# A change to a kernel

A Trainium2 kernel in raw Bass. Each change is traced through the code before it is run; then its result is given, and at the end why.

## The inputs

From the reference program:

~~~python
kernel_name = 'mk_gnn_preln_d1_gnn_r32_f0fe2a'
~~~

The reference program's inputs, by name, type and shape:

~~~text
x: float32 [50000, 160]
src: int32 [25000]
dst: int32 [25000]
edge_attr_32: float32 [25000, 32]
node_vec1: float32 [50000, 1]
L0_gnn_W1: float32 [64, 8, 64]
L0_gnn_W2: float32 [32, 8, 64]
L0_gnn_W3: float32 [64, 8, 32]
L0_gnn_W4: float32 [32, 8, 32]
L0_gnn_Wm: float32 [160, 160]
L0_gnn_bm: float32 [160]
L0_gnn_Wu: float32 [320, 160]
L0_gnn_bu: float32 [160]
~~~

## The kernel

This version passes the check below. Lines that stand in the diff are not repeated here, as marked.

~~~python
import numpy as np
import concourse.bass as bass
from concourse import mybir
from contextlib import ExitStack
N_NODES, N_EDGES = 50000, 25000
D, DE = 160, 32
MUL0, MUL1, MB = 64, 32, 8
P = 128
EPS = 1e-5
RPP = 8
GROUP = P * RPP
NG = -(-N_NODES // GROUP)
TAIL_ROWS = N_NODES - (NG - 1) * GROUP
TAIL_P = TAIL_ROWS // RPP
TAIL_A = TAIL_P // 16 * 16
XS = 4
TPC = 4
CHUNK = TPC * P
NC = -(-N_EDGES // CHUNK)
E_PAD = NC * CHUNK
PAIR = 2 * P
# ... lines 22 to 28 stand in the diff
C_S1 = 1.0 / np.sqrt(2.0) / np.sqrt(MUL0 * MB)
C_S2 = 1.0 / np.sqrt(2.0) / (np.sqrt(3.0) * np.sqrt(MUL1 * MB))
C_V1 = 1.0 / np.sqrt(2.0) / np.sqrt(MUL0 * MB)
C_V2 = 1.0 / np.sqrt(2.0) / np.sqrt(MUL1 * MB)
def gnn_program(nc, x, dst_cols, src_cols, src_rows, attr_t, w1, w2, w3, w4, wm_bm_t, wu_top_blocks,
                wu_bot, bu, eye, delta, select, places, spare, out, h_rows):
    f32, i32 = mybir.dt.float32, mybir.dt.int32
    ALU, ACT = mybir.AluOpType, mybir.ActivationFunctionType
    ctx = ExitStack()
    def sb(name, shape, dt=f32):
        return ctx.enter_context(nc.sbuf_tensor(name, shape, dt))
    def sem(name):
        return ctx.enter_context(nc.semaphore(name))
    with ctx:
        psum = ctx.enter_context(nc.psum_tensor("psum", [P, 8, 512], f32))
# ... lines 44 to 59 stand in the diff
        prod = [sb(f"prod{s}", [P, PROD]) for s in range(2)]
        p_s = [t[:, 0:PS].rearrange("p (n b e) -> p n b e", n=2, b=2) for t in prod]
        p_v = [t[:, AT_V:AT_Y].rearrange("p (i k b e) -> p i k b e", i=3, k=2, b=2) for t in prod]
        p_y = [t[:, AT_Y:PROD].rearrange("p (u i e) -> p u i e", u=2, i=3) for t in prod]
        x_sb = prod[1][:, 0:XS * RPP * D].rearrange("p (s r d) -> p s r d", s=XS, r=RPP)
        xb = prod[1][:, 5120:7680].rearrange("p (s r d) -> p s r d", s=2, r=RPP)
        hT = prod[1][:, 7680:8960].rearrange("p (h n) -> p h n", h=2)
        wut = prod[1][:, 8960:10240].rearrange("p (b d) -> p b d", b=8)
        hn = prod[0][:, 0:2560].rearrange("p (s h n) -> p s h n", s=2, h=2)
        y_sb = prod[0][:, AT_Y:AT_Y + 2560].rearrange("p (s r d) -> p s r d", s=2, r=RPP)
        bst = sb("bst", [P, RPP, 6])
        mv = sb("mv", [P, RPP, 2])
        std = sb("std", [P, RPP])
        r0, r1, r2 = sb("r0", [P, RPP]), sb("r1", [P, RPP]), sb("r2", [P, RPP])
        rstd = sb("rstd", [P, 2, RPP])
        nbias = sb("nbias", [P, 2, RPP])
        dst_all = sb("dst_all", [P, NC * TPC], i32)
        src_all = sb("src_all", [P, NC * TPC], i32)
        src_f, neg_src = sb("src_f", [P, NC * TPC]), sb("neg_src", [P, NC * TPC])
        to_spare = sb("to_spare", [P, NC * 2, 2])
        src_row = sb("src_row", [P, 2, CHUNK], i32)
        attr = sb("attr", [P, 2, 4, 2, CHUNK])
        xg = sb("xg", [P, NXG, TPC, D])
# ... lines 83 to 90 stand in the diff
        row_i = sb("row_i", [P, 2, TPC], i32)
        w_in, w_in2, idx_in, bu_in = sem("w_in"), sem("w_in2"), sem("idx_in"), sem("bu_in")
        prep, w_ready, wc_mm, wut_ready, xb_ready = (
            sem(n) for n in ("prep", "w_ready", "wc_mm", "wut_ready", "xb_ready"))
        x_in = [sem(f"x_in{s}") for s in range(XS)]
        y_out = [sem(f"y_out{s}") for s in range(2)]
        h_out = [sem(f"h_out{s}") for s in range(2)]
        stats_done, mv_ready, std_ready, rstd_step, norm_ready = (
            sem(n) for n in ("stats_done", "mv_ready", "std_ready", "rstd_step", "norm_ready"))
        h_ready, hT_full, hT_ready, out_full, y_ready = (
            sem(n) for n in ("h_ready", "hT_full", "hT_ready", "out_full", "y_ready"))
        src_in = [sem(f"src_in{s}") for s in range(2)]
        attr_in = [sem(f"attr_in{s}") for s in range(2)]
# ... lines 104 to 114 stand in the diff
            return dram[g * GROUP:(g + 1) * GROUP, :].rearrange("(p r) d -> p r d", r=RPP)
        def tail_of(dram, p0, p1):
            return dram[TB + p0 * RPP:TB + p1 * RPP, :].rearrange("(p r) d -> p r d", r=RPP)
        def arrivals(g, slots):
            return 16 * (g // slots + 1) + (16 if g == NG - 1 else 0)
        N_W, N_W2 = 2, 12
        @block.sync
        def _(sp):
            node_loads = [(ident[:], eye), (wut, wu_top_blocks)]
            edge_loads = [
                (deltas[:], delta), (sel[:], select), (place[:], places), (spare_row[:], spare),
                (w1_raw[:], w1), (w2_raw[:], w2), (w3_raw[:], w3), (w4_raw[:], w4),
                (wmT_a[:], wm_bm_t[0:P, :]), (wmT_b[:], wm_bm_t[P:D, :]),
                (wub_a[:], wu_bot[0:P, :]), (wub_b[:], wu_bot[P:D, :]),
            ]
            assert len(node_loads) == N_W and len(edge_loads) == N_W2
            sp.dma_start(x_sb[:, 0], rows_of(x, 0)).then_inc(x_in[0], 16)
            sp.dma_start(bu_all[:], bu.partition_broadcast(P)).then_inc(bu_in, 16)
            for dst, src in node_loads:
                sp.dma_start(dst, src).then_inc(w_in, 16)
            for g in range(1, XS):
                sp.dma_start(x_sb[:, g], rows_of(x, g)).then_inc(x_in[g], 16)
            for dst, src in edge_loads:
                sp.dma_start(dst, src).then_inc(w_in2, 16)
            sp.dma_start(dst_all[:], dst_cols).then_inc(idx_in, 16)
            sp.dma_start(src_all[:], src_cols).then_inc(idx_in, 16)
            def edge_load(k):
                s = k % 2
                if k >= 2:
# ... lines 144 to 152 stand in the diff
                if g < NG - 1:
                    sp.dma_start(x_sb[:, g % XS], rows_of(x, g)).then_inc(x_in[g % XS], 16)
                else:
                    sp.dma_start(x_sb[0:TAIL_A, g % XS], tail_of(x, 0, TAIL_A)).then_inc(x_in[g % XS], 16)
                    sp.dma_start(x_sb[TAIL_A:TAIL_P, g % XS], tail_of(x, TAIL_A, TAIL_P)).then_inc(x_in[g % XS], 16)
            def store(dram, g, tile, done):
                if g < NG - 1:
                    sp.dma_start(rows_of(dram, g), tile).then_inc(done, 16)
                else:
                    sp.dma_start(tail_of(dram, 0, TAIL_A), tile[0:TAIL_A]).then_inc(done, 16)
                    sp.dma_start(tail_of(dram, TAIL_A, TAIL_P), tile[TAIL_A:TAIL_P]).then_inc(done, 16)
            for g in range(NG):
                if g + XS < NG:
                    node_load(g + XS)
                sp.wait_ge(h_ready, 2 * g + 2)
                store(h_rows, g, hn[:, g % 2].rearrange("p h (r d) -> p (h r) d", d=D), h_out[g % 2])
                if g >= 1:
                    sp.wait_ge(y_ready, 4 * g)
                    store(out, g - 1, y_sb[:, (g - 1) % 2], y_out[(g - 1) % 2])
                if g == NG - 3:
                    edge_load(0)
                    edge_load(1)
            sp.wait_ge(y_ready, 4 * NG)
            store(out, NG - 1, y_sb[:, (NG - 1) % 2], y_out[(NG - 1) % 2])
            for k in range(2, NC):
                edge_load(k)
            sp.wait_ge(added, 16 * (2 + TPC * NC))
        @block.tensor
        def _(pe):
            pe.wait_ge(w_in, 16 * N_W)
            def transpose_half(n, s, half):
                pe.wait_ge(h_ready, n + 1)
                for b in range(5):
                    o = bank[half][:, b * P:b * P + P] if b < 4 else bank[2 + half][:, 0:P]
                    last = nc.tensor.transpose(o, hn[:, s, half, b * P:b * P + P], ident[:])
                last.then_inc(hT_full, 1)
            def update_half(n, half):
                pe.wait_ge(hT_ready, n + 1)
                for t in range(2):
                    if n >= 2:
                        pe.wait_ge(y_ready, 2 * n + t - 3)
                    o = bank[4 + 2 * half + t]
                    for pair in range(2):
                        r = 2 * pair + t
                        for u in range(2):
                            last = nc.tensor.matmul(
                                o[:, pair * D:pair * D + D], hT[:, half, (r + u) * P:(r + u) * P + P], wut[:, 2 * r + u],
                                start=(pair == 0 and u == 0), stop=(pair == 1 and u == 1), skip_group_check=True)
                    last.then_inc(out_full, 1)
            transpose_half(0, 0, 0)
            transpose_half(1, 0, 1)
            pe.wait_ge(wut_ready, 1)
            update_half(0, 0)
            for g in range(1, NG):
                transpose_half(2 * g, g % 2, 0)
                update_half(2 * g - 1, 1)
                transpose_half(2 * g + 1, g % 2, 1)
                update_half(2 * g, 0)
            update_half(2 * NG - 1, 1)
            def gathered(k):
# ... lines 213 to 283 stand in the diff
            combine_weights()
            pe.wait_ge(w_ready, 7)
            gathered(0)
            fill_s(0)
# ... lines 288 to 313 stand in the diff
                act.wait_ge(mv_ready, g + 1)
                nc.scalar.activation(std[:], mv[:, :, 1], ACT.Sqrt, bias=eps_ap[:]).then_inc(std_ready, 1)
            def node_norm(g, half):
                s = g % 2
                act.wait_ge(norm_ready, g + 1)
                if g >= 2:
                    act.wait_ge(h_out[s], 16 * (g // 2))
                for t in range(4 * half, 4 * half + 4):
                    at = D * (t % 4)
                    last = nc.scalar.activation(hn[:, s, half, at:at + D], x_sb[:, g % XS, t], ACT.Relu,
                                                bias=nbias[:, s, t:t + 1], scale=rstd[:, s, t:t + 1])
                last.then_inc(h_ready, 1)
            def node_evac(n, half):
                act.wait_ge(hT_full, n + 1)
                nc.scalar.activation(hT[:, half, 0:4 * P], bank[half], ACT.Copy)
                nc.scalar.activation(hT[:, half, 4 * P:5 * P], bank[2 + half][:, 0:P], ACT.Copy).then_inc(hT_ready, 1)
            act.wait_ge(prep, 1)
            nc.scalar.activation(warm[:], eps_ap[:], ACT.Sqrt)
            node_sqrt(0)
            node_norm(0, 0)
            node_sqrt(1)
            for g in range(NG):
                node_norm(g, 1)
                node_evac(2 * g, 0)
                if g + 1 < NG:
                    node_norm(g + 1, 0)
                node_evac(2 * g + 1, 1)
                if g + 2 < NG:
                    node_sqrt(g + 2)
                if g == 0:
                    act.wait_ge(w_in2, 16 * N_W2)
                    nc.scalar.activation(w1_sb[:], w1_raw[:], ACT.Copy, scale=float(C_S1)).then_inc(w_ready, 1)
                    nc.scalar.activation(w2_sb[:], w2_raw[:], ACT.Copy, scale=float(C_S2)).then_inc(w_ready, 1)
                    nc.scalar.activation(w3_sb[:], w3_raw[:], ACT.Copy, scale=float(C_V1)).then_inc(w_ready, 1)
                    nc.scalar.activation(w4_sb[:], w4_raw[:], ACT.Copy, scale=float(C_V2)).then_inc(w_ready, 1)
                if g == 1:
                    act.wait_ge(idx_in, 32)
                    nc.scalar.activation(src_f[:], src_all[:], ACT.Copy)
                    nc.scalar.activation(neg_src[:], src_all[:], ACT.Copy, scale=-1.0)
                    of_pair = src_all[:].rearrange("p (h t) -> p h t", t=2)
                    for t in range(2):
                        last = nc.scalar.activation(to_spare[:, :, t], of_pair[:, :, t], ACT.Identity, scale=-1.0,
                                                    bias=spare_row[:, t:t + 1])
                    last.then_inc(src_ready, 1)
            def equality(k):
                s = k % 2
                act.wait_ge(src_in[s], 16 * (k // 2 + 1))
                if k >= 1:
                    act.wait_ge(eq_ready, k)
                for u in range(TPC):
                    pair = src_row[:, s, u // 2 * PAIR:u // 2 * PAIR + PAIR]
                    last = nc.scalar.activation(apart[:, u], pair, ACT.Square, bias=neg_src[:, TPC * k + u:TPC * k + u + 1])
                last.then_inc(apart_ready, 1)
                act.wait_ge(apart_ready, k + 1)
                if k >= 2:
                    act.wait_ge(msg_full, 2 * (k - 1))
                nc.scalar.activation(equal[:, s], apart[:], ACT.Relu, scale=-1.0, bias=one[:]).then_inc(eq_ready, 1)
            def gathered_out(k):
# ... lines 372 to 378 stand in the diff
                nc.scalar.activation(raw_msg[:, 2 * half:2 * half + 2, 0:D],
                                     bank[6 + half][:, 0:2 * D].rearrange("p (t d) -> p t d", t=2),
                                     ACT.Copy).then_inc(raw_ready, 1)
            def msg_out(k, half):
                act.wait_ge(msg_full, 2 * k + half + 1)
                if k >= 2 and half == 0:
                    act.wait_ge(added, 16 * (2 + TPC * (k - 1)))
                nc.scalar.activation(msg[:, k % 2, 2 * half:2 * half + 2],
# ... lines 387 to 396 stand in the diff
                front, back = k < NC, k >= 1
# ... lines 398 to 419 stand in the diff
                for r in range(4):
                    ranges = [(32 * r, P)] if r != 1 else [(32, 64), (64, P)]
                    for a, b in ranges:
                        nc.vector.tensor_tensor(wut[a:b, 2 * r, a - 32 * r:b - 32 * r], wut[a:b, 2 * r, a - 32 * r:b - 32 * r],
                                                ident[a:b, a:b], ALU.add)
                    b, c0 = 32 * r + 32, P - 32 * r
                    last = nc.vector.tensor_tensor(wut[0:b, 2 * r + 1, c0:c0 + b], wut[0:b, 2 * r + 1, c0:c0 + b],
                                                   ident[0:b, 0:b], ALU.add)
                last.then_inc(wut_ready, 1)
            def node_stats(g):
                dve.wait_ge(x_in[g % XS], arrivals(g, XS))
                for t in range(RPP):
                    last = nc.vector.bn_stats(bst[:, t], x_sb[:, g % XS, t])
                last.then_inc(stats_done, 1)
                dve.wait_ge(stats_done, g + 1)
                for t in range(RPP):
                    last = nc.vector.bn_aggr(mv[:, t], bst[:, t])
                last.then_inc(mv_ready, 1)
            def node_newton(g):
                s, step = g % 2, 4 * g
                var, mean = mv[:, :, 1], mv[:, :, 0]
                dve.wait_ge(std_ready, g + 1)
                nc.vector.reciprocal(r0[:], std[:]).then_inc(rstd_step, 1)
                dve.wait_ge(rstd_step, step + 1)
                nc.vector.scalar_tensor_tensor(r1[:], var, EPS, r0[:], ALU.add, ALU.mult).then_inc(rstd_step, 1)
                dve.wait_ge(rstd_step, step + 2)
                nc.vector.scalar_tensor_tensor(r2[:], r1[:], -0.5, r0[:], ALU.mult, ALU.mult).then_inc(rstd_step, 1)
                dve.wait_ge(rstd_step, step + 3)
                nc.vector.scalar_tensor_tensor(rstd[:, s], r2[:], 1.5, r0[:], ALU.add, ALU.mult).then_inc(rstd_step, 1)
                dve.wait_ge(rstd_step, step + 4)
                nc.vector.scalar_tensor_tensor(nbias[:, s], mean, -1.0, rstd[:, s],
                                               ALU.mult, ALU.mult).then_inc(norm_ready, 1)
            def node_add(g, half):
                s = g % 2
                if half == 0:
                    dve.wait_ge(xb_ready, g + 1)
                    if g >= 2:
                        dve.wait_ge(y_out[s], 16 * (g // 2))
                for b in range(2 * half, 2 * half + 2):
                    dve.wait_ge(out_full, 4 * g + b + 1)
                    a0, a1 = 4 * (b // 2) + b % 2, 4 * (b // 2) + 4
                    nc.vector.tensor_tensor(
                        y_sb[:, s, a0:a1:2], bank[4 + b][:, 0:2 * D].rearrange("p (t d) -> p t d", t=2),
                        xb[:, s, a0:a1:2], ALU.add).then_inc(y_ready, 1)
            node_stats(0)
            node_newton(0)
            node_stats(1)
            node_newton(1)
            add_identity()
            node_stats(2)
            for g in range(NG):
                node_add(g, 0)
                if g + 2 < NG:
                    node_newton(g + 2)
                if g + 3 < NG:
                    node_stats(g + 3)
                node_add(g, 1)
            dve.wait_ge(w_in2, 16 * N_W2)
            nc.vector.tensor_copy(raw_msg[:, :, D:W], place[:, 0:4].rearrange("p (t c) -> p t c", t=2).unsqueeze(1)
                                  .broadcast_to([P, 2, 2, 2])).then_inc(place_ready, 1)
            def rows(k):
                s = k % 2
                dve.wait_ge(msg_ready, 2 * k + 2)
                found = msg[:, s].rearrange("p (h t) w -> p h (t w)", t=2)[:, :, D:2 * W:W + 1]
                nc.vector.scalar_tensor_tensor(shift[:, s].rearrange("p (h t) -> p h t", t=2), found, place[:, 4:5],
                                               to_spare[:, 2 * k:2 * k + 2], ALU.is_gt, ALU.mult).then_inc(row_step, 1)
                dve.wait_ge(row_step, k + 1)
                nc.vector.tensor_tensor(row_i[:, s], shift[:, s], src_f[:, TPC * k:TPC * k + TPC],
                                        ALU.add).then_inc(row_ready, 1)
            dve.wait_ge(y_out[0], arrivals(NG - 1, 2))
            dve.wait_ge(y_out[1], 16 * (NG // 2))
# ... lines 491 to 514 stand in the diff
            pool.wait_ge(prep, 1)
            for t in range(2):
                pool.dma_start(out[N_NODES + P * t:N_NODES + P * t + P, :], zero_rows[:]).then_inc(added, 16)
            def gather(k, t):
                nc.gpsimd.indirect_dma_start(
                    out=xg[:, k % NXG, t], out_offset=None, in_=h_rows,
                    in_offset=bass.IndirectOffsetOnAxis(ap=dst_all[:, TPC * k + t:TPC * k + t + 1], axis=0)
                ).then_inc(xg_in[k % NXG], 16)
            def scatter(k, t):
                nc.gpsimd.indirect_dma_start(
                    out=out, out_offset=bass.IndirectOffsetOnAxis(ap=row_i[:, k % 2, t:t + 1], axis=0),
                    in_=msg[:, k % 2, t, 0:D], in_offset=None, compute_op=ALU.add).then_inc(added, 16)
            pool.wait_ge(bu_in, 16)
            for g in range(NG):
                pool.wait_ge(x_in[g % XS], arrivals(g, XS))
                if g >= 2:
                    pool.wait_ge(y_ready, 4 * (g - 1))
                nc.gpsimd.tensor_tensor(xb[:, g % 2], x_sb[:, g % XS], bu_all[:].unsqueeze(1).broadcast_to([P, RPP, D]),
                                        ALU.add).then_inc(xb_ready, 1)
            pool.wait_ge(idx_in, 32)
            pool.wait_ge(h_out[0], arrivals(NG - 1, 2))
            pool.wait_ge(h_out[1], 16 * (NG // 2))
            for k in range(NXG):
                for t in range(TPC):
                    gather(k, t)
            pool.wait_ge(y_out[0], arrivals(NG - 1, 2))
            pool.wait_ge(y_out[1], 16 * (NG // 2))
            for k in range(NC):
                ahead = k + NXG
                for half in range(2):
                    if half == 0:
                        pool.wait_ge(row_ready, k + 1)
                    pool.wait_ge(added, 16 * (2 + TPC * k + 2 * half))
                    scatter(k, 2 * half)
                    scatter(k, 2 * half + 1)
                    if ahead < NC:
                        if half == 0:
                            pool.wait_ge(t_full, 2 * k + 2)
                        gather(ahead, 2 * half)
                        gather(ahead, 2 * half + 1)
def kernel(**inputs):
    import numpy as _np
    import concourse.bacc as _bacc
    from concourse import mybir as _mybir
    from concourse.bass_utils import run_bass_kernel_spmd as _run
    get = lambda n: _np.ascontiguousarray(inputs[n])
    pad = E_PAD - N_EDGES
    dst = _np.concatenate([get("dst"), _np.zeros(pad, _np.int32)])
    src = _np.concatenate([get("src"), (N_NODES + P + _np.arange(N_EDGES, E_PAD) % P).astype(_np.int32)])
    attr = _np.concatenate([get("edge_attr_32"), _np.zeros((pad, DE), _np.float32)])
    order = _np.array([[MB * kind and (MB + 3 * b + kind - 1) or b for kind in range(4) for b in (4 * 0 + b4, 4 + b4)]
                       for b4 in range(4)])
# ... lines 567 to 595 stand in the diff
    nc = _bacc.Bacc("TRN2", target_bir_lowering=False, num_devices=1)
    args = {}
    for name, a in arrays.items():
        arrays[name] = a = _np.ascontiguousarray(a)
        args[name] = nc.dram_tensor(name, a.shape, _mybir.dt.from_np(a.dtype), kind="ExternalInput").ap()
    out = nc.dram_tensor("out", (OUT_ROWS, D), _mybir.dt.float32, kind="ExternalOutput").ap()
# ... lines 602 to 605 stand in the diff
~~~

## The check

Each version is built for the chip and then run in the instruction-level simulator with its race detector on. The run must end, and the outputs must be finite and agree with the reference within bounds. A version can fail by a data race, a semaphore race, a deadlock, NaN or inf, wrong values, a read of memory that it has not written, or a refusal by the build. The simulator fills memory that was never written with NaN and refuses most reads of bytes that still belong to an earlier tile. The race detector takes semaphore waits and drains, with what follows from them, as order. Queue order serves between TensorE's matmuls and transposes, except in the row-tile case below; on another engine it does not order a compute instruction's write after an earlier compute instruction's read, whatever the distance. It also counts as data races, when nothing orders them, two engines on one PSUM bank and 32-partition quadrant, reads included; two matmuls from different row tiles of one tiling mode into one bank and quadrant; and two Pool instructions in which different Q7 cores both read or both write the same 16 partitions, the cores being counted from each operand's start partition. A wait on an engine's compute instruction covers its earlier compute instructions. Most reads of SBUF or PSUM bytes last written under another tensor's name are refused, padding included.

## Change 1, to the kernel above

~~~diff
--- before.py
+++ after.py
@@ -22,7 +22,8 @@
 SPARE = 2 * P
 OUT_ROWS = N_NODES + SPARE
 W = D + 2
-NXG = 3
+NXG = 4
+STEPS = 7
 PS, PV, PY = 2048, 2048, 3072
 AT_V, AT_Y = PS, PS + 3 * PV
 PROD = PS + 3 * PV + PY
@@ -44,16 +45,16 @@
         bank = [psum[:, i] for i in range(8)]
         ident = sb("ident", [P, P])
         deltas = sb("deltas", [P, MUL1])
-        sel = sb("sel", [P, 5, P])
+        sel = sb("sel", [P, 2, P])
         place = sb("place", [P, 6])
         spare_row = sb("spare_row", [P, 2])
         w1_raw, w1_sb = sb("w1_raw", [P, 4, MUL0]), sb("w1_sb", [P, 4, MUL0])
         w2_raw, w2_sb = sb("w2_raw", [P, 2, MUL0]), sb("w2_sb", [P, 2, MUL0])
-        w3_raw, w3_sb = sb("w3_raw", [P, 2, P]), sb("w3_sb", [P, 2, P])
+        w3_raw, w3_sb = sb("w3_raw", [MUL0, 2, P]), sb("w3_sb", [MUL0, 2, P])
         w4_raw, w4_sb = sb("w4_raw", [P, 2, MUL1]), sb("w4_sb", [P, 2, MUL1])
         wmT_a, wmT_b = sb("wmT_a", [P, D + 1]), sb("wmT_b", [D - P, D + 1])
         wub_a, wub_b = sb("wub_a", [P, D]), sb("wub_b", [D - P, D])
-        wc_s, wc_v = sb("wc_s", [P, D]), sb("wc_v", [3 * MUL1 + 1, D])
+        wc_a, wc_b = sb("wc_a", [P, D]), sb("wc_b", [P, D])
         bu_all = sb("bu_all", [P, D])
         eps_ap, one, warm = sb("eps_ap", [P, 1]), sb("one", [P, 1]), sb("warm", [P, 1])
         zero_rows = sb("zero_rows", [P, D])
@@ -83,8 +84,7 @@
         hgT = sb("hgT", [P, 2, 2, CHUNK])
         apart = sb("apart", [P, TPC, PAIR])
         equal = sb("equal", [P, 2, TPC, PAIR])
-        tp_s = sb("tp_s", [P, CHUNK])
-        tp_v = sb("tp_v", [3 * MUL1 + 1, CHUNK])
+        tp_a, tp_b = sb("tp_a", [P, CHUNK]), sb("tp_b", [P, CHUNK])
         raw_msg = sb("raw_msg", [P, TPC, W])
         msg = sb("msg", [P, 2, TPC, W])
         shift = sb("shift", [P, 2, TPC])
@@ -104,11 +104,17 @@
         xg_in = [sem(f"xg_in{s}") for s in range(NXG)]
         t_full, t_ready, s_fill, v_fill, y_fill, product = (
             sem(n) for n in ("t_full", "t_ready", "s_fill", "v_fill", "y_fill", "product"))
-        s_full, v_full, raw_full, msg_full = (sem(n) for n in ("s_full", "v_full", "raw_full", "msg_full"))
-        s_ready, v_ready, raw_ready, msg_ready = (sem(n) for n in ("s_ready", "v_ready", "raw_ready", "msg_ready"))
+        sums_full, raw_full, msg_full = (sem(n) for n in ("sums_full", "raw_full", "msg_full"))
+        a_ready, b_ready, raw_ready, msg_ready = (sem(n) for n in ("a_ready", "b_ready", "raw_ready", "msg_ready"))
         src_ready, apart_ready, eq_ready, place_ready = (
             sem(n) for n in ("src_ready", "apart_ready", "eq_ready", "place_ready"))
         row_step, row_ready, added = sem("row_step"), sem("row_ready"), sem("added")
+        def fill_banks(k):
+            at = -k % 4
+            return [(at + j) % 4 for j in range(4)]
+        def pair(b0, b1):
+            lo, hi = min(b0, b1), max(b0, b1)
+            return lo, hi, psum[:, lo:hi + 1:hi - lo]
         block = ctx.enter_context(nc.Block())
         TB = (NG - 1) * GROUP
         def rows_of(dram, g):
@@ -144,9 +150,9 @@
                     sp.wait_ge(apart_ready, k - 1)
                 sp.dma_start(src_row[:, s], src_rows[k].partition_broadcast(P)).then_inc(src_in[s], 16)
                 if k >= 2:
-                    sp.wait_ge(product, 5 * (k - 1))
-                sp.dma_start(attr[:, s].rearrange("p k b e -> p (k b e)"),
-                             attr_t[k].unsqueeze(1).broadcast_to([4, 32, 8 * CHUNK])).then_inc(attr_in[s], 16)
+                    sp.wait_ge(product, STEPS * (k - 1))
+                sp.dma_start(attr[:, s].rearrange("(u b) k j e -> u b (k j e)", b=4),
+                             attr_t[k].unsqueeze(0).broadcast_to([MUL1, 4, 8 * CHUNK])).then_inc(attr_in[s], 16)
             def node_load(g):
                 sp.wait_ge(h_ready, 2 * (g - XS) + 2)
                 sp.wait_ge(xb_ready, g - XS + 1)
@@ -213,71 +219,88 @@
                 b = k % NXG
                 pe.wait_ge(xg_in[b], 16 * TPC * (k // NXG + 1))
                 for part in range(2):
-                    pe.wait_ge((s_ready, v_ready)[part], k - 1) if k >= 2 else None
+                    if k >= 2:
+                        pe.wait_ge((a_ready, b_ready)[part], k - 1)
                     for t in range(TPC):
                         last = nc.tensor.transpose(bank[4 + part][:, t * P:t * P + P], xg[:, b, t, 32 * part:32 * part + P], ident[:])
                     last.then_inc(t_full, 1)
+            def spread(o, k, j):
+                rows = slice(32 * j, 32 * j + 32)
+                return nc.tensor.matmul(bank[o], sel[rows, 0], hgT[rows, k % 2, 0], start=True, stop=True)
             def fill_s(k):
+                b0, b1, _, _ = fill_banks(k)
                 pe.wait_ge(t_ready, 2 * k + 1)
                 if k >= 1:
-                    pe.wait_ge(product, 5 * (k - 1) + 4)
-                for n in range(2):
-                    mm = nc.tensor.matmul(bank[n], sel[:, n], hgT[:, k % 2, 0], start=True, stop=True)
-                mm.then_inc(s_fill, 1)
-            def fill_v(k, i, pos, freed):
+                    pe.wait_ge(product, STEPS * (k - 1) + 4)
+                spread(min(b0, b1), k, 0)
+                spread(max(b0, b1), k, 1).then_inc(s_fill, 1)
+            def fill_v01(k):
+                _, _, b2, b3 = fill_banks(k)
+                if k >= 1:
+                    pe.wait_ge(product, STEPS * k)
+                spread(b2, k, 2)
+                spread(b3, k, 3).then_inc(v_fill, 1)
+            def fill_v2_y(k):
+                b0, b1, b2, _ = fill_banks(k)
+                lo, hi = min(b1, b2), max(b1, b2)
                 pe.wait_ge(t_ready, 2 * k + 2)
-                if freed:
-                    pe.wait_ge(product, freed)
-                nc.tensor.matmul(bank[pos], sel[:, 2 + i], hgT[:, k % 2, 1], start=True, stop=True).then_inc(v_fill, 1)
-            def fill_y(k):
-                pe.wait_ge(product, 5 * k + 2)
-                for u in range(2):
-                    mm = nc.tensor.matmul(bank[2 + u], w3_sb[:, u, :], hgT[:, k % 2, 0], start=True, stop=True)
+                pe.wait_ge(product, STEPS * k + 1)
+                nc.tensor.matmul(bank[b0], sel[MUL0:P, 1], hgT[MUL0:P, k % 2, 1], start=True, stop=True).then_inc(v_fill, 1)
+                for u, o in sorted(enumerate((lo, hi)), key=lambda uo: uo[1] == b2):
+                    if o == b2:
+                        pe.wait_ge(product, STEPS * k + 2)
+                    mm = nc.tensor.matmul(bank[o], w3_sb[:, u], hgT[0:MUL0, k % 2, 0], start=True, stop=True)
                 mm.then_inc(y_fill, 1)
-            def scalars(k):
+            def sums(k):
                 q = k % 2
-                pe.wait_ge(product, 5 * k + 4)
-                pe.wait_ge(t_ready, 2 * min(k + 1, NC - 1) + 1)
-                terms = [(w1_sb, 2 * n, p_s[q][:, n]) for n in range(2)] + [(w2_sb, 0, p_v[q][:, i, 1]) for i in range(3)]
-                for m, (w, at, p) in enumerate(terms):
-                    for j in range(2):
-                        mm = nc.tensor.matmul(bank[4][MUL0 * j:MUL0 * j + MUL0, :], w[:, at + j, :], p[:, j],
-                                              start=(m == 0), stop=(m == 4))
-                mm.then_inc(s_full, 1)
-            def vectors(k):
-                q = k % 2
-                pe.wait_ge(product, 5 * k + 5)
-                pe.wait_ge(t_ready, 2 * min(k + 1, NC - 1) + 2)
-                for m in range(4):
-                    for i in range(3):
-                        w, p = (deltas[:], p_y[q][:, m, i]) if m < 2 else (w4_sb[:, m - 2, :], p_v[q][:, i, 0, m - 2])
-                        mm = nc.tensor.matmul(bank[5][MUL1 * i:MUL1 * i + MUL1, :], w, p, start=(m == 0), stop=(m == 3))
-                mm.then_inc(v_full, 1)
+                pe.wait_ge(product, STEPS * (k + 1))
+                pe.wait_ge(t_ready, 2 * min(k + 2, NC))
+                scalar = [(w1_sb[:, 2 * n + j], p_s[q][:, n, j]) for n in range(2) for j in range(2)] \
+                    + [(w2_sb[:, j], p_v[q][:, 0, 1, j]) for j in range(2)]
+                vector = [[(deltas[:], p_y[q][:, u, i]) for u in range(2)]
+                          + [(w4_sb[:, j], p_v[q][:, i, 0, j]) for j in range(2)] for i in range(3)]
+                for m in range(6):
+                    w, p = scalar[m]
+                    for h in range(2):
+                        nc.tensor.matmul(bank[4][32 * h:32 * h + 32, :], w[:, 32 * h:32 * h + 32], p, start=(m == 0), stop=(m == 5))
+                    for g in range(2):
+                        rows = slice(64 + 32 * g, 96 + 32 * g)
+                        if m < 4:
+                            w, p = vector[2 * g][m]
+                            nc.tensor.matmul(bank[4][rows, :], w, p, start=(m == 0), stop=(m == 3))
+                        else:
+                            w, p = vector[1][2 * g + m - 4]
+                            mm = nc.tensor.matmul(bank[5][rows, :], w, p, start=(m == 4), stop=(m == 5))
+                mm.then_inc(sums_full, 1)
             def messages(k, half):
-                pe.wait_ge(s_ready, k + 1)
-                pe.wait_ge(v_ready, k + 1)
-                pe.wait_ge(msg_ready, max(0, 2 * k - 1 + half))
+                pe.wait_ge(a_ready, k + 1)
+                pe.wait_ge(b_ready, k + 1)
+                if k >= 1:
+                    pe.wait_ge(msg_ready, 2 * k - 1 + half)
                 for u in range(2):
                     t = 2 * half + u
-                    nc.tensor.matmul(bank[6 + half][:, u * D:u * D + D], tp_s[:, t * P:t * P + P], wc_s[:],
+                    nc.tensor.matmul(bank[6 + half][:, u * D:u * D + D], tp_a[:, t * P:t * P + P], wc_a[:],
                                      start=(u == 0), stop=False, skip_group_check=True)
-                    mm = nc.tensor.matmul(bank[6 + half][:, u * D:u * D + D], tp_v[:, t * P:t * P + P], wc_v[:],
+                    mm = nc.tensor.matmul(bank[6 + half][:, u * D:u * D + D], tp_b[:, t * P:t * P + P], wc_b[:],
                                           start=False, stop=(u == 1), skip_group_check=True)
                 mm.then_inc(raw_full, 1)
             def merge(k, half):
                 pe.wait_ge(eq_ready, k + 1)
                 pe.wait_ge(raw_ready, 2 * k + half + 1)
-                for v in range(2):
-                    for u in range(2):
-                        mm = nc.tensor.matmul(bank[6 + half][:, v * W:v * W + W],
-                                              equal[:, k % 2, 2 * half + u, v * P:v * P + P], raw_msg[:, 2 * half + u, :],
-                                              start=(v == 0 and u == 0), stop=(v == 1 and u == 1), skip_group_check=True)
+                terms = [(0, 0, 0), (0, 1, 0), (1, 1, 0), (1, 0, D)]
+                for n, (v, u, c) in enumerate(terms):
+                    mm = nc.tensor.matmul(bank[6 + half][:, v * W + c:v * W + W],
+                                          equal[:, k % 2, 2 * half + u, v * P:v * P + P], raw_msg[:, 2 * half + u, c:W],
+                                          start=(n == 0), stop=(n == 3), skip_group_check=True)
                 mm.then_inc(msg_full, 1)
             def combine_weights():
                 pe.wait_ge(y_ready, 4 * NG)
                 pe.wait_ge(w_in2, 16 * N_W2)
-                for rows, o, p0 in ((slice(0, MUL0), bank[6], 0), (slice(0, MUL0), bank[6], MUL0),
-                                    (slice(MUL0, D + 1), bank[7], 0)):
+                s_rows = slice(0, MUL0)
+                v_rows = [slice(MUL0 + 32 * i, MUL0 + 32 * i + 32) for i in range(3)]
+                b_row = slice(D, D + 1)
+                for rows, o, p0 in ((s_rows, bank[6], 0), (v_rows[0], bank[6], 64), (v_rows[2], bank[6], 96),
+                                    (b_row, bank[7], 0), (v_rows[1], bank[7], 64), (v_rows[1], bank[7], 96)):
                     p1 = p0 + rows.stop - rows.start
                     nc.tensor.matmul(o[p0:p1, 0:D], wmT_a[:, rows], wub_a[:], start=True, stop=False)
                     nc.tensor.matmul(o[p0:p1, 0:D], wmT_b[:, rows], wub_b[:], start=False, stop=True).then_inc(wc_mm, 1)
@@ -288,26 +311,21 @@
             for k in range(NC + 1):
                 front, back = k < NC, k >= 1
                 if front:
-                    fill_v(k, 0, 2, 5 * k)
+                    fill_v01(k)
                 if back:
-                    scalars(k - 1)
+                    sums(k - 1)
                 if front:
-                    fill_v(k, 1, 0, 5 * k + 1)
-                    fill_v(k, 2, 1, 5 * k + 1)
-                if back:
-                    vectors(k - 1)
-                if front:
-                    fill_y(k)
+                    fill_v2_y(k)
+                if k + 1 < NC:
+                    gathered(k + 1)
                 if back:
                     messages(k - 1, 0)
                     messages(k - 1, 1)
                 if k + 1 < NC:
-                    gathered(k + 1)
+                    fill_s(k + 1)
                 if back:
                     merge(k - 1, 0)
                     merge(k - 1, 1)
-                if k + 1 < NC:
-                    fill_s(k + 1)
         @block.scalar
         def _(act):
             def node_sqrt(g):
@@ -372,7 +390,7 @@
                 for part in range(2):
                     act.wait_ge(t_full, 2 * k + part + 1)
                     if k >= 2:
-                        act.wait_ge((y_fill, v_fill)[part], (k - 1, 3 * (k - 1))[part])
+                        act.wait_ge((y_fill, v_fill)[part], (k - 1, 2 * (k - 1))[part])
                     nc.scalar.activation(hgT[:, k % 2, part], bank[4 + part], ACT.Copy).then_inc(t_ready, 1)
             def raw_out(k, half):
                 act.wait_ge(raw_full, 2 * k + half + 1)
@@ -387,10 +405,10 @@
                                      bank[6 + half][:, 0:2 * W].rearrange("p (t d) -> p t d", t=2),
                                      ACT.Copy).then_inc(msg_ready, 1)
             act.wait_ge(src_ready, 1)
-            act.wait_ge(wc_mm, 3)
-            nc.scalar.activation(wc_s[0:MUL0], bank[6][0:MUL0, 0:D], ACT.Copy).then_inc(w_ready, 1)
-            nc.scalar.activation(wc_s[MUL0:P], bank[6][MUL0:P, 0:D], ACT.Copy).then_inc(w_ready, 1)
-            nc.scalar.activation(wc_v[:], bank[7][0:3 * MUL1 + 1, 0:D], ACT.Copy).then_inc(w_ready, 1)
+            act.wait_ge(wc_mm, 6)
+            nc.scalar.activation(wc_a[:], bank[6][:, 0:D], ACT.Copy).then_inc(w_ready, 1)
+            nc.scalar.activation(wc_b[0:1], bank[7][0:1, 0:D], ACT.Copy).then_inc(w_ready, 1)
+            nc.scalar.activation(wc_b[MUL0:P], bank[7][MUL0:P, 0:D], ACT.Copy).then_inc(w_ready, 1)
             act.wait_ge(place_ready, 1)
             gathered_out(0)
             for k in range(NC + 1):
@@ -398,22 +416,22 @@
                 if front:
                     equality(k)
                 if back:
-                    act.wait_ge(s_full, k)
-                    nc.scalar.activation(tp_s[:], bank[4], ACT.Copy).then_inc(s_ready, 1)
-                    act.wait_ge(v_full, k)
-                    nc.scalar.activation(tp_v[0:3 * MUL1], bank[5][0:3 * MUL1, :], ACT.Copy).then_inc(v_ready, 1)
-                    raw_out(k - 1, 0)
-                    raw_out(k - 1, 1)
+                    act.wait_ge(sums_full, k)
+                    nc.scalar.activation(tp_a[:], bank[4], ACT.Copy).then_inc(a_ready, 1)
+                    nc.scalar.activation(tp_b[MUL0:P], bank[5][MUL0:P, :], ACT.Copy).then_inc(b_ready, 1)
                 if k + 1 < NC:
                     gathered_out(k + 1)
                 if back:
+                    raw_out(k - 1, 0)
+                    raw_out(k - 1, 1)
                     msg_out(k - 1, 0)
                     msg_out(k - 1, 1)
         @block.vector
         def _(dve):
             nc.vector.memset(eps_ap[:], EPS)
             nc.vector.memset(one[:], 1.0)
-            nc.vector.memset(tp_v[3 * MUL1:3 * MUL1 + 1, :], 1.0)
+            nc.vector.memset(tp_b[0:MUL0, :], 1.0)
+            nc.vector.memset(wc_b[0:MUL0, :], 0.0)
             nc.vector.memset(zero_rows[:], 0.0).then_inc(prep, 1)
             def add_identity():
                 dve.wait_ge(w_in, 16 * N_W)
@@ -491,24 +509,26 @@
             for k in range(NC + 2):
                 s = k % 2
                 if k < NC:
+                    b0, b1, b2, b3 = fill_banks(k)
                     dve.wait_ge(attr_in[s], 16 * (k // 2 + 1))
                     dve.wait_ge(s_fill, k + 1)
                     if k >= 2:
-                        dve.wait_ge(s_full, k - 1)
-                    nc.vector.tensor_tensor(p_s[s], psum[:, 0:2].unsqueeze(2).broadcast_to([P, 2, 2, CHUNK]),
+                        dve.wait_ge(sums_full, k - 1)
+                    nc.vector.tensor_tensor(p_s[s], pair(b0, b1)[2].unsqueeze(2).broadcast_to([P, 2, 2, CHUNK]),
                                             attr[:, s, 0].unsqueeze(1).broadcast_to([P, 2, 2, CHUNK]),
                                             ALU.mult).then_inc(product, 1)
                 if k >= 2:
                     rows(k - 2)
                 if k < NC:
-                    if k >= 2:
-                        dve.wait_ge(v_full, k - 1)
-                    for i, pos in enumerate((2, 0, 1)):
-                        dve.wait_ge(v_fill, 3 * k + i + 1)
-                        nc.vector.tensor_tensor(p_v[s][:, i], bank[pos].unsqueeze(1).unsqueeze(1).broadcast_to([P, 2, 2, CHUNK]),
+                    for i, o in enumerate((b2, b3, b0)):
+                        dve.wait_ge(v_fill, 2 * k + (1, 1, 2)[i])
+                        nc.vector.tensor_tensor(p_v[s][:, i], bank[o].unsqueeze(1).unsqueeze(1).broadcast_to([P, 2, 2, CHUNK]),
                                                 attr[:, s, 0:2 + i:1 + i], ALU.mult).then_inc(product, 1)
+                    for i in (1, 2):
+                        dve.wait_ge(product, STEPS * k + 2 + i + (i == 2) * 1)
+                        nc.vector.tensor_tensor(p_v[s][:, 0, 1], p_v[s][:, 0, 1], p_v[s][:, i, 1], ALU.add).then_inc(product, 1)
                     dve.wait_ge(y_fill, k + 1)
-                    nc.vector.tensor_tensor(p_y[s], psum[:, 2:4].unsqueeze(2).broadcast_to([P, 2, 3, CHUNK]),
+                    nc.vector.tensor_tensor(p_y[s], pair(b1, b2)[2].unsqueeze(2).broadcast_to([P, 2, 3, CHUNK]),
                                             attr[:, s, 1:4].rearrange("p k u e -> p u k e"), ALU.mult).then_inc(product, 1)
         @block.gpsimd
         def _(pool):
@@ -567,29 +587,31 @@
     attr_t = attr[:, order.ravel()].reshape(NC, CHUNK, 4, 8).transpose(0, 2, 3, 1)
     hid = _np.concatenate([_np.arange(MUL0)] + [MUL0 + i + 3 * _np.arange(MUL1) for i in range(3)])
     w1, w2, w3, w4 = (get(f"L0_gnn_W{i}") for i in (1, 2, 3, 4))
-    wm, wu = get("L0_gnn_Wm"), get("L0_gnn_Wu")
+    wm, wu = get("L0_gnn_Wm"), get("L0_gnn_Wu")[:, hid]
+    wu_top, wu_low = wu[:D][hid], wu[D:]
     eye = _np.eye(D, dtype=_np.float32)
     zeros = _np.zeros((P, D), _np.float32)
-    rep = _np.arange(P) % MUL1
-    picks = [rep, MUL1 + rep] + [MUL1 + 3 * rep + i for i in range(3)]
+    spot = _np.arange(P)
+    spread = (spot[:, None] % MUL1 == spot[None, :] // 4).astype(_np.float32)
+    late = spread * (spot[:, None] >= 96)
     own = (2.0 ** (60 - _np.arange(P, dtype=_np.float64))).reshape(P, 1)
     arrays = {
-        "x": get("x"),
+        "x": get("x")[:, hid],
         "dst_cols": dst.reshape(NC * TPC, P).T,
         "src_cols": src.reshape(NC * TPC, P).T,
         "src_rows": src.reshape(NC, CHUNK),
         "attr_t": attr_t.reshape(NC, 4, 8 * CHUNK),
-        "w1": w1.reshape(2, 32, 2, 4, MUL0).transpose(3, 1, 0, 2, 4).reshape(P, 4, MUL0),
-        "w2": w2.reshape(32, 2, 4, MUL0).transpose(2, 0, 1, 3).reshape(P, 2, MUL0),
-        "w3": _np.concatenate([w3.reshape(MUL0, 2, P), zeros[:MUL0, 0:P, None].transpose(0, 2, 1).repeat(2, axis=1)]),
-        "w4": w4.reshape(32, 2, 4, MUL1).transpose(2, 0, 1, 3).reshape(P, 2, MUL1),
+        "w1": w1.reshape(2, 32, 2, 4, MUL0).transpose(1, 3, 0, 2, 4).reshape(P, 4, MUL0),
+        "w2": w2.reshape(32, 2, 4, MUL0).transpose(0, 2, 1, 3).reshape(P, 2, MUL0),
+        "w3": w3.reshape(MUL0, 2, 4, MUL1).transpose(0, 1, 3, 2).reshape(MUL0, 2, P),
+        "w4": w4.reshape(32, 2, 4, MUL1).transpose(0, 2, 1, 3).reshape(P, 2, MUL1),
         "wm_bm_t": _np.concatenate([wm[hid], get("L0_gnn_bm").reshape(1, D)]).T,
         "wu_top_blocks": _np.stack([b for r in range(4) for b in (
-            _np.concatenate([zeros[:32 * r], wu[:P - 32 * r]]),
-            _np.concatenate([wu[P - 32 * r:D], zeros[:96 - 32 * r]]))], axis=1),
-        "wu_bot": wu[D:], "bu": get("L0_gnn_bu").reshape(D), "eye": eye[:P, :P],
-        "delta": _np.tile(eye[:MUL1, :MUL1], (4, 1)),
-        "select": _np.stack([_np.eye(P, dtype=_np.float32)[:, c] for c in picks], axis=1),
+            _np.concatenate([zeros[:32 * r], wu_top[:P - 32 * r]]),
+            _np.concatenate([wu_top[P - 32 * r:D], zeros[:96 - 32 * r]]))], axis=1),
+        "wu_bot": wu_low, "bu": get("L0_gnn_bu").reshape(D)[hid], "eye": eye[:P, :P],
+        "delta": _np.repeat(eye[:MUL1, :MUL1], 4, axis=0),
+        "select": _np.stack([spread, late], axis=1),
         "places": _np.concatenate([own, 0 * own + 2.0 ** 70, 0 * own, own, 2.5 * own, own], axis=1).astype(_np.float32),
         "spare": (N_NODES + _np.arange(P, dtype=_np.float32).reshape(P, 1) + _np.array([[0, P]], _np.float32)),
     }
@@ -602,4 +624,4 @@
     h_rows = nc.dram_tensor("h_rows", (N_NODES, D), _mybir.dt.float32, kind="Internal").ap()
     gnn_program(nc, *args.values(), out, h_rows)
     got = _run(nc, [arrays], core_ids=[0]).results[0]["out"]
-    return got[:N_NODES]
+    return got[:N_NODES, _np.argsort(hid)]
~~~

### Trace

1. Hunks in order.
- Constants: `NXG` 3→4, `STEPS = 7`.
- Tiles: `sel` [P,2,P], `w3_raw/w3_sb` on 64 partitions, `wc_a/wc_b`, `tp_a/tp_b`.
- Semaphores: `sums_full`, `a_ready`, `b_ready`; helpers `fill_banks` and `pair`.
- SP: `attr` load with a new partition order, and a wait on `STEPS * (k - 1)`.
- PE: `spread`, `fill_s`, `fill_v01`, `fill_v2_y` (banks 0-3), `sums` (banks 4, 5), `messages`, a trimmed `merge`, six weight groups, new loop order.
- ACT: `v_fill` counts, `wc_mm` 6, evacuations, order.
- DVE: memsets, rotated banks, two in-place adds.
- Host: feature permutation `hid`, replication order, inverse permutation.

2. Space. The two `prod` take 90,112 B, `attr` 32,768, `xg` 10,240, `hgT` and `equal` 8,192 each, `apart`, `src_row` and the two `tp` 4,096 each. With the rest the total is about 186.5 KB, against roughly 208 KiB usable. No shortage.

3. Bank rotation. `at = -k % 4` gives k=0: [0,1,2,3]; k=1: [3,0,1,2]; k=2: [2,3,0,1]; k=3: [1,2,3,0]. Banks b0..b3 of k+1 are b3,b0,b1,b2 of k. `pair` at k=1 gives slice 0:4:3, banks 0 and 3, low first. `fill_s` puts scalars 0-31 into the lower bank, so n=0 matches.

4. Are banks 0-3 refilled too early? Products of k: 7k+1 reads b0,b1; +2 b2; +3 b3; +4 b0; +5,+6 touch SBUF only; +7 b1,b2. `fill_v2_y` writes b0 and b1 after `STEPS * k + 1`; the `sorted` key puts b2 last, after `STEPS * k + 2`. `fill_s(k+1)` writes old b3,b0 after 7k+4. `fill_v01(k+1)` writes old b1,b2 after 7(k+1). Each rewrite follows the DVE read, and this also orders writes from different row tiles in one bank. Within one call, row tiles go to different banks.

5. Row tiles and completion. `s_fill` sits on the second spread, from row tile 32. The Trainium skill's tensor engine page has matmuls starting and ending in program order, and the check says a wait covers earlier instructions. Both banks are full when DVE starts. A reading of k=1's `p_s` over banks 0 and 3 leaves 1 and 2 to PE; the step addresses only two banks.

6. hgT. Part 0 rows hold s 0-31, s 32-63, v0, v1; part 1 is features 32-159, so rows 96-127 are v2, and `late` zeros rows 64-95. Operand partitions match in every matmul (32j, 64:128, 0:64). The overwrite by `gathered_out(k)` waits `y_fill` k-1 and `v_fill` 2(k-1), exactly the last fills of k-2.

7. Banks 4 and 5. Iteration k: `sums(k-1)` waits `t_ready` 2·min(k+1, NC), so transposes of k are evacuated; for the last, 98, reached. `gathered(k+1)` waits `a_ready`/`b_ready` k. For k+1=1 no such wait exists, but `fill_v2_y(0)` already waited `t_ready` 2, so the earlier transposes have been read.

8. `sums` contents. Bank 4 rows 0-63 take six scalar terms in two column tiles; 64-95 take v0, 96-127 v2, four terms each. Bank 5 rows 64-95 take v1 terms 0,1, rows 96-127 terms 2,3, and `wc_b` holds v1's weights in both blocks. Each quadrant has its own `start`, which clears only its own quadrant. Product of all is awaited at 7k for chunk k-1.

9. DVE adds. The first waits 7k+3 (i=0,1 written), the second 7k+5 (first add and i=2 written). `p_v[0,1]` is then the dot product over i, used once with `w2_sb`. `p_s` waited `sums_full` k-1, so the whole `prod` slot of k-2 was free.

10. Unwritten bytes? `tp_b[0:64]` is 1, `wc_b[0:64]` is 0 before `prep`; ACT waited `prep` before writing `wc_b[0:1]` with the bias. Rows 64-127 come from bank 7. K=128 therefore reads only written bytes and adds the bias once. `w_ready` is 4+3=7; `wc_mm` gets six increments.

11. `tp_a` reuse: ACT waits `sums_full` k+1, whose matmuls follow `messages(k-1)` on PE. `raw_msg` reuse: `messages(k,half)` waits `msg_ready` 2k-1+half, which follows that half's previous merge.

12. `merge`: the first matmul clears the bank bits. (1,1,0) overwrites columns W..2W, and (1,0,D) adds only the two marker columns. A tile-1 edge with a match in tile 0 gets 2^70 in column D+1, exceeds 2.5·own and goes to a spare row, so its missing data is not returned. Without a match the omitted term is zero. Values stay right.

13. Cycles. PE iteration k: gathered(k+1), messages, fill_s(k+1), merge. ACT: sums out, gathered_out(k+1), raw_out, msg_out, the same order. `fill_s(k+1)` needs product 7k+4; DVE's `rows(k-2)` needs `msg_ready` from ACT iteration k-1, already reachable. Pool's first four batches are gathered before scattering; batch k+4 waits `t_full` 2k+2, and its slot's counts grow by 64 each. The last trip k=49 only runs sums, messages and merges. No loop closes.

14. Layout. `spread` sends channel m to partitions 4m..4m+3, and `w1`, `w2`, `w4`, `w3` and `delta` all use partition 4m+b. `attr` needs b = p mod 4, which "(u b)" with a source broadcast over u gives logically. `wu`, `bu`, `x` are permuted by `hid`; LayerNorm is indifferent to order, the identity block stays, and `argsort(hid)` undoes it.

15. Is that `attr` destination legal? Its view has dims u (four partitions), b (one partition), then 4096 elements. The Trainium skill's DMA page warns that a non-leading SBUF dim stepping whole partitions builds and runs but is mis-addressed on the chip. Here u and b are adjacent and together equal one 128-partition walk, so a merged pattern is possible; the printed lines do not show whether the builder merges it, while the source cannot merge. If unmerged and modelled as on the chip, b=1..3 would land beyond `attr`'s row. A simulator with flat indexing gives the intended rows. This stays open.

16. Weighing: semaphores, banks and algebra all close. The riskiest new access is the `attr` load; the full-walk "(u b)" view is what favours it, without settling it. The forecast is a pass, with that DMA the main way to wrong values or foreign bytes.

Verdict before the run: it passes the check (chance of passing: 71 in 100).

### Result

The version was refused by the build.

~~~text
AssertionError: Cannot rearrange SBTensorHandle or PSumTensorHandle across different partitions
  line 625, in kernel: gnn_program(nc, *args.values(), out, h_rows)
  line 127, in gnn_program: @block.sync
  line 179, in _: edge_load(0)
  line 154, in edge_load: sp.dma_start(attr[:, s].rearrange("(u b) k j e -> u b (k j e)", b=4),
~~~

## Trying a fix

The message refuses a rearrange of an SBUF tensor across partitions, reached from `edge_load(0)`. Step 15 left this line open but foresaw wrong addresses, not a refusal. `attr[:, s].rearrange("(u b) k j e -> u b (k j e)", b=4)` splits the 128 partitions into 32 by 4; the unchanged kernel rearranged only the free dims. The destination needs no split: walked in order, partition 4u+b must receive row b. A source of shape [32, 4, 4096] already delivers the rows in that order, just as [4, 32, 4096] filled the same 128 rows before. The repair must restore the free-dim view and keep the new source. No other printed SBUF or PSUM rearrange splits or merges partitions.

~~~diff
--- before.py
+++ after.py
@@ -152,5 +152,5 @@
                 if k >= 2:
                     sp.wait_ge(product, STEPS * (k - 1))
-                sp.dma_start(attr[:, s].rearrange("(u b) k j e -> u b (k j e)", b=4),
+                sp.dma_start(attr[:, s].rearrange("p k b e -> p (k b e)"),
                              attr_t[k].unsqueeze(0).broadcast_to([MUL1, 4, 8 * CHUNK])).then_inc(attr_in[s], 16)
             def node_load(g):
~~~

The destination view is the one that passed before, and the source still holds 32 × 4 × 4096 elements, so row b reaches partition 4u+b, as `w1` to `w4` and `delta` expect. Bytes, semaphores and counts stay the same. The source now has its zero step outermost, which the builder must match to 128 partitions. The refusal came early, so row tiles at 96, strided bank pairs or the race detector may still object; a pass remains likelier. Chance of passing: 77 in 100.

The patched version passed the check.

The run confirms that the build takes the unsplit view and that the change's data layout passes the check; the patched version was not run on a chip. The patch cures the fault for the check and gives up no overlap or part of the change.

## Why change 1 failed

The deciding rule comes from the message: a rearrange of an SBUF or PSUM handle may not cross its partition axis. The Trainium skill's DMA page says that an SBUF-side view whose later dim steps whole partitions builds and runs but is mis-addressed; this builder refuses such a view at the rearrange. Before the change, the view kept `p` alone in front, and the split into groups stood on the DRAM source.

On a chip. The build refuses this version, so no program exists and nothing reaches a chip.

The trace in hindsight. Step 15 reached the right line but left it open. It asked whether the `attr` destination is legal, recalled that such a view "builds and runs", and weighed a merged pattern, a mis-addressed one and a simulator with flat indexing. Refusal by the builder was not among the outcomes, though the step saw that u and b both step partitions. Step 14 had already accepted the same view because it gives the layout "logically", and step 16 counted "the full-walk "(u b)" view" in its favour and forecast a pass, which the refusal proves wrong.

The printed code gave a warning. The removed line used `"p k b e -> p (k b e)"`, and the other SBUF and PSUM rearranges shown keep `p` alone in front; those that split rows with `"(p r) d -> p r d"` act on DRAM. This was the one new view that divided an on-chip partition axis.

The recounts of product steps, bank order and `t_ready` up to 98 agree with the code. The failing version stopped in the build before any of them could be tested; the patched version, which keeps those lines, passed as a whole.

To carry over. When a change adds or alters a view of an on-chip tensor, for a DMA or for an engine instruction, check that every `rearrange` on an SBUF or PSUM handle leaves the partition axis whole. A split such as `(u b)` belongs on the DRAM side, where the matching element order can carry it.
